# A change to a kernel

A Trainium2 kernel in raw Bass. Each change is traced through the code before it is run; then its result is given, and at the end why.

## The inputs

From the reference program:

~~~python
kernel_name = 'mk_seq_preln_d2_jaxref_r4_0c2a8e'
~~~

The reference program's inputs, by name, type and shape:

~~~text
L0_attn_hidden_states: float32 [16, 512, 256]
L0_attn_Wq: float32 [256, 256]
L0_attn_Wk: float32 [256, 256]
L0_attn_Wv: float32 [256, 256]
L0_attn_Wo: float32 [256, 256]
L0_ffn_w_gate: int32 [768, 256]
L0_ffn_w_up: int32 [768, 256]
L0_ffn_w_down: int32 [256, 768]
L1_attn_norm_g: float32 [256]
L1_attn_norm_b: float32 [256]
L1_attn_f_Win: float32 [1024, 256]
L1_attn_f_convw: float32 [512, 1, 4]
L1_attn_f_convb: float32 [512]
L1_attn_f_Wx: float32 [48, 512]
L1_attn_f_Wdt: float32 [512, 16]
L1_attn_f_bdt: float32 [512]
L1_attn_f_Alog: float32 [512, 16]
L1_attn_f_D: float32 [512]
L1_attn_f_Wout: float32 [256, 512]
L1_attn_b_Win: float32 [1024, 256]
L1_attn_b_convw: float32 [512, 1, 4]
L1_attn_b_convb: float32 [512]
L1_attn_b_Wx: float32 [48, 512]
L1_attn_b_Wdt: float32 [512, 16]
L1_attn_b_bdt: float32 [512]
L1_attn_b_Alog: float32 [512, 16]
L1_attn_b_D: float32 [512]
L1_attn_b_Wout: float32 [256, 512]
L1_ffn_w_gate: float32 [704, 256]
L1_ffn_w_up: float32 [704, 256]
L1_ffn_w_down: float32 [256, 704]
~~~

## The kernel

This version passes the check below. Parts that the changes do not touch are left out, as marked.

~~~python
from contextlib import ExitStack
import concourse.bass as bass
from concourse import mybir
ALU = mybir.AluOpType
ACT = mybir.ActivationFunctionType
AX = mybir.AxisListType
F32 = mybir.dt.float32
BF16 = mybir.dt.bfloat16
I32 = mybir.dt.int32
U32 = mybir.dt.uint32
P = 128
EPS = 1e-5
# ... lines 13 to 21 left out
        self.sem, self.per = sem, per
    def at(self, b, n):
        b, off = b if isinstance(b, tuple) else (b, 0)
        return b * self.per + (off * self.per + n)
def block_kernel(nc, x, Wq, Wk, Wv, Wo, l0_gate, l0_up, l0_down, norm_g, norm_b, mamba, l1_gate, l1_up, l1_down, out):
    B, T, D = x.shape
    NT = T // P
    KD = D // P
    HEADS, HD = 16, 16
    G = 4
    NG = HEADS // G
    FH = l0_gate.shape[0]
    NF = FH // P
    DI, DR = mamba[0]["Wdt"].shape
    NM = DI // P
    NS = mamba[0]["Alog"].shape[1]
# ... lines 38 to 42 left out
    TAPS = mamba[0]["convw"].shape[2]
    PAD = TAPS - 1
# ... lines 45 to 48 left out
    NU = len(UNITS)
    with ExitStack() as ctx:
# ... lines 51 to 54 left out
        ident = sb("ident", [P, P])
# ... lines 56 to 64 left out
        winT = [sb(f"winT{r}", [P, KD, 2 * DI]) for r in range(2)]
        wxT = [sb(f"wxT{r}", [P, NM, P]) for r in range(2)]
        wdtT = sb("wdtT", [P, DI])
        woutT = [sb(f"woutT{r}", [P, NM, D]) for r in range(2)]
# ... lines 69 to 75 left out
        bdt = sb("bdt", [P, 2, NM])
# ... lines 77 to 79 left out
        xM = sb("xM", [P, NT, D])
        xF = sb("xF", [P, NT, D])
        arena_m = sb("arena_m", [P, 14368])
        at = [0]
# ... lines 84 to 88 left out
        hb = [v[:, 0:NM * T].rearrange("p (m t) -> p m t", m=NM) for v in hb_flat]
# ... lines 90 to 94 left out
        zs = carve(arena_m, NM * T, view="p (m t) -> p m t", m=NM)
        yT_flat = carve(arena_m, NT * DI)
        yT = yT_flat.rearrange("p (i d) -> p i d", i=NT)
        expx = yT_flat.rearrange("p (m t) -> p m t", m=NM)
        lnb = hb[1]
        used_m = at[0]
        xnT = sb("xnT", [P, KD, T])
        xd = sb("xd", [P, T])
        bS = sb("bS", [P, 2, T])
        hc = sb("hc", [P, 2, DI])
        Ct = sb("Ct", [P, NT, NS])
        vx = sb("vx", [P, NT, HEADS, 2 * HD])
        arena_a = sb("arena_a", [P, 11776])
        at[0] = 0
# ... lines 109 to 120 left out
        xparts = big.bitcast(BF16)[:, 0:3 * KD * T].rearrange("p (c k t) -> p c k t", c=3, k=KD)
        xrest = xT
# ... lines 123 to 138 left out
        psum = ctx.enter_context(nc.psum_tensor("psum", [P, 8, T], F32))
        MB = [psum[:, i, :] for i in range(4)]
        OB = [psum[:, 4 + i, :] for i in range(4)]
# ... lines 142 to 166 left out
        a_sq = signal("a_sq", NG * NU * G)
# ... lines 168 to 172 left out
        a_on = signal("a_on", NG)
        a_onT_ps = signal("a_onT_ps", KD)
        a_onT = signal("a_onT", KD)
        a_wo = signal("a_wo", 2)
        a_res = signal("a_res", 2)
        f_xT_ps = signal("f_xT_ps", KD)
        f_hi = signal("f_hi", KD)
        f_rest = signal("f_rest", KD)
        f_lo = signal("f_lo", 2)
        f_gu = signal("f_gu", NF)
        f_sg = signal("f_sg", NF)
        f_h = signal("f_h", NF)
# ... lines 185 to 191 left out
        m_up = signal("m_up", 2 * 2 * NM)
        m_z_ps = signal("m_z_ps", 2 * NM)
        m_zs = signal("m_zs", 2 * NM)
        m_conv = signal("m_conv", 2 * PAD * NM)
# ... lines 196 to 199 left out
        m_ct = signal("m_ct", 2)
        m_dt_ps = signal("m_dt_ps", 2 * NM)
        m_sp = signal("m_sp", 2 * (NM + 4))
        m_relu = signal("m_relu", 2 * NM)
# ... lines 204 to 219 left out
        m_yg = signal("m_yg", 2 * NM)
        m_op = signal("m_op", 2 * 2)
        m_res = signal("m_res", 2 * 2)
# ... lines 223 to 234 left out
        at[0] = 0
# ... lines 236 to 242 left out
        at[0] = 0
# ... lines 244 to 248 left out
        for r in range(2):
            for k in range(KD):
                for j0 in range(0, 8, 4):
                    jobs.append(("mamba", [(P, s_win[r][:, j, k * P:(k + 1) * P]) for j in range(j0, j0 + 4)],
                                 winT[r][:, k, j0 * P:(j0 + 4) * P], P))
            jobs.append(("mamba", [(P, s_wx[r][:, m * P:(m + 1) * P]) for m in range(NM)],
                         wxT[r][:, :, :].rearrange("p m c -> p (m c)"), P))
            for k0 in range(0, NM, 2):
                jobs.append(("mamba", [(P, s_wout[r][:, j, k * P:(k + 1) * P]) for k in (k0, k0 + 1) for j in range(KD)],
                             woutT[r][:, k0:k0 + 2, :].rearrange("p k c -> p (k c)"), P))
        jobs.append(("mamba", [(P, s_wdt[:, m, :]) for m in range(NM)], wdtT[:, :], P))
        for s, dst in ((0, gT0), (1, uT0)):
            v = s_flt[s].rearrange("p (j d) -> p j d", j=NF)
            for k in range(KD):
                for j0 in range(0, NF, 3):
                    jobs.append(("cast", [(P, v[:, j, k * P:(k + 1) * P]) for j in range(j0, j0 + 3)],
                                 dst[:, k, j0 * P:(j0 + 3) * P], P))
# ... lines 266 to 269 left out
        for s, dst in ((0, gT1), (1, uT1)):
            v = s_fp4[s].rearrange("p (j d) -> p j d", j=8)
            for k in range(KD):
                for j0 in range(0, 8, 4):
                    dv = dst[:, k, :].rearrange("p (q j) -> p j q", j=8)[:, j0:j0 + 4, :]
# ... lines 275 to 278 left out
            jobs.append(("fp42", [(P, v[:, j, k * P:k * P + w]) for j in range(KD)], dT1[0:w, k, :], P))
        NJ = len(jobs)
        QOPS = QHEAD + QTAIL
        small_loads, mamba_loads = 2 + 2 * 5, 2 * (1 + 2 + 1 + 1)
        BESIDE = [
            (0, "t3", [("q_stat", 0)]),
            (0, 0, [("q_norm", 0)]), (0, 1, [("q_turn", 0), ("a_stat", 0)]), (0, 2, [("q_gu", 0)]), (0, 3, [("q_hid", 0), ("q_gu", 1)]),
# ... lines 286 to 302 stand in the diff
                if name in work and not (isinstance(b, int) and not 0 <= b + ahead < B):
                    work[name](b + ahead if isinstance(b, int) else (b, ahead), k)
        def alone(work, b, fp4):
            for name, k in IN_ORDER:
                if name in work and name.startswith("q_") == fp4:
                    work[name](b, k)
        def back(b, r):
            if r:
                return b, 0
            if not isinstance(b, int):
# ... lines 313 to 319 stand in the diff
        @block.sync
        def _(sp):
            for r in range(2):
                w = mamba[r]
                sp.dma_start(s_win[r], w["Win"].rearrange("(j p) d -> p j d", p=P)).then_inc(loaded["mamba"].sem, 16)
                sp.wait_ge(zero_set.sem, 3)
                sp.dma_start(s_wx[r][0:2 * NS, :], w["Wx"][DR:DR + 2 * NS, :]).then_inc(loaded["mamba"].sem, 16)
# ... lines 327 to 337 left out
            for dst, w in ((wq, Wq), (wk, Wk), (wv, Wv), (wo, Wo)):
                sp.dma_start(dst[:, :, :], w.rearrange("(k p) n -> p k n", p=P)).then_inc(loaded["attn"].sem, 16)
            with nc.allow_non_contiguous_dma(reason="a few kilobytes of vectors"):
                for dst, w in ((ng, norm_g), (nb, norm_b)):
                    sp.dma_start(dst[:, :], w.rearrange("(k p) -> p k", p=P)).then_inc(loaded["small"].sem, 16)
                for r in range(2):
                    w = mamba[r]
                    sp.dma_start(convw[:, r, :, :], w["convw"].rearrange("(m p) o k -> p m (o k)", p=P)).then_inc(loaded["small"].sem, 16)
                    for dst, n in ((convb, "convb"), (bdt, "bdt"), (Dp, "D")):
                        sp.dma_start(dst[:, r, :], w[n].rearrange("(m p) -> p m", p=P)).then_inc(loaded["small"].sem, 16)
# ... lines 348 to 351 left out
            def spread_b(b, r, n):
# ... lines 353 to 355 left out
                elif n >= 2:
                    sp.wait_ge(m_dbu_pool.sem, m_dbu_pool.at(b, NS * r + n - 1))
                    sp.wait_ge(m_dbu_dve.sem, m_dbu_dve.at(b, NS * r + n - 1))
                sp.dma_start(bS[:, c, :], xd[n:n + 1, :].unsqueeze(1).to_broadcast([1, P, T])).then_inc(m_bs[c].sem, 16)
            def sequence(b):
# ... lines 361 to 363 left out
                for n in range(NS):
                    spread_b(b, 0, n)
                if not isinstance(b, int):
                    store((b, -1), b - 1)
                elif b:
                    store(b - 1, b - 1)
                for n in range(NS):
                    spread_b(b, 1, n)
            def store(b, index):
                sp.wait_ge(q_out.sem, q_out.at(b, 2))
                sp.dma_start(y_v[index], xF[:, :, :]).then_inc(y_out.sem, 16)
            sequence(0)
            with sp.Fori(1, B - 1) as b:
                sequence(b)
            sequence(B - 1)
            store(B - 1, B - 1)
            sp.wait_ge(y_out.sem, y_out.at(B - 1, 16))
        @block.gpsimd
        def _(pool):
            pool.memset(ident[:, :], 0.0).then_inc(ones_set.sem, 1)
            pool.wait_ge(ones_set.sem, 1)
            pool.affine_select(out=ident[:, :], in_=ident[:, :], compare_op=ALU.not_equal, fill=1.0, base=0,
                               pattern=[[-1, P]], channel_multiplier=1).then_inc(const_set.sem, 1)
            pool.memset(s_wx[0], 0.0).then_inc(zero_set.sem, 1)
            pool.memset(s_wx[1], 0.0).then_inc(zero_set.sem, 1)
            pool.memset(s_wdt, 0.0).then_inc(zero_set.sem, 1)
            pool.memset(vx[:, :, :, HD:2 * HD], 1.0).then_inc(const_set.sem, 1)
            def causal_mask(b, gu):
                pool.wait_ge(a_sq.sem, a_sq.at(b, G * (gu + 1)))
                apart(pool)
                blocks = len(UNITS[gu % NU])
# ... lines 395 to 406 stand in the diff
                tmp = magic[c][:, 0:cols]
                pool.wait_ge(head.sem, head_done)
                pool.tensor_tensor(x, x, tmp, ALU.add).then_inc(done.sem, 1)
                pool.wait_ge(done.sem, done.at(b, first + 1))
                pool.tensor_tensor(x, x, tmp, ALU.subtract).then_inc(done.sem, 1)
                pool.wait_ge(done.sem, done.at(b, first + 2))
                pool.tensor_tensor(xb, xb, fsc[c][:, 0:nblk].unsqueeze(2).to_broadcast([P, nblk, FP4_BLOCK]),
# ... lines 414 to 420 stand in the diff
                    pool.wait_ge(m_res.sem, m_res.at(b, 0))
                pool.tensor_tensor(xM[:, :, :], xA[:, :, :], xl, ALU.add).then_inc(m_xl.sem, 1)
            def softplus_sum(b, r):
                for c in range(2):
                    pool.wait_ge(m_relu.sem, m_relu.at(b, NM * r + 2 * (c + 1)))
                    pool.wait_ge(m_sp.sem, m_sp.at(b, (NM + 4) * r + 4 * (c + 1)))
                    v = slice(2 * c, 2 * c + 2)
                    pool.tensor_tensor(dt[:, v, :], dt[:, v, :], lnb[:, v, :], ALU.add).then_inc(m_dl.sem, 1)
            def inflow(b, r, n):
                s = NS * r + n
                if n == 0:
                    pool.wait_ge(m_dt.sem, m_dt.at(b, 8 * (r + 1)))
                elif n == 1:
# ... lines 434 to 438 left out
                pool.tensor_tensor(hb[(n + 1) % 2][:, v, :], bS[:, n % 2, :].unsqueeze(1).to_broadcast([P, NM // 2, T]),
                                   du[:, v, :], ALU.mult).then_inc(m_dbu_pool.sem, 1)
            def add_last(b, r, n):
                s = NS * r + n
# ... lines 443 to 448 left out
            def sequence(b):
                for r in range(2):
                    side(work, b, r, "t0")
                    side(work, b, r, "t1")
# ... lines 453 to 472 left out
        def _(act):
# ... lines 474 to 477 left out
            for n in range(1, NJ, 2):
                _, srcs, dst, w = jobs[n]
                act.wait_ge(setup_ps.sem, n + 1)
                src = psum[0:dst.shape[0], n % 8, 0:len(srcs) * w]
                if len(dst.shape) == 3:
                    src = src.rearrange("p (j q) -> p j q", j=len(srcs))
                act.copy(dst, src).then_inc(setup_act.sem, 1)
            act.wait_ge(setup_dve.sem, (NJ + 1) // 2)
            def exponentials():
                act.preload_act_table_set("natural_log_exp_and_others")
# ... lines 488 to 492 left out
            def attn_turn(b, _):
                for k in range(KD):
                    act.wait_ge(a_xT_ps.sem, a_xT_ps.at(b, k + 1))
                    act.copy(xT[:, k, :], OB[2 + k]).then_inc(a_xT.sem, 1)
            def attn_k(b, _):
                for k in range(KD):
                    act.wait_ge(a_k_ps.sem, a_k_ps.at(b, k + 1))
                    act.copy(kT[:, k, :], OB[2 + k]).then_inc(a_k.sem, 1)
            def attn_q(b, _):
                for k in range(KD):
                    act.wait_ge(a_q_ps.sem, a_q_ps.at(b, k + 1))
                    for j in range(G):
                        act.activation(qm[:, k, j, :], OB[2 + k], ACT.Copy, scale=qmask[:, j:j + 1]).then_inc(a_q.sem, 1)
            def attn_sums(b, g):
# ... lines 507 to 509 left out
                act.activation(oT, OB[3], ACT.Identity, bias=epsrow[:, 0:1]).then_inc(a_ot.sem, 1)
            def squares(b, gu, heads):
# ... lines 512 to 514 left out
                for j in heads:
                    w = gu * G + j
                    act.wait_ge(a_s_ps.sem, a_s_ps.at(b, w + 1))
                    act.activation(asq[:, gu % 2, j, 0:n], OB[w % 3][:, 0:n], ACT.Square).then_inc(a_sq.sem, 1)
# ... lines 519 to 522 left out
            def attn_onturn(b, _):
                for k in range(KD):
                    act.wait_ge(a_onT_ps.sem, a_onT_ps.at(b, k + 1))
                    act.copy(xT[:, k, :], OB[k]).then_inc(a_onT.sem, 1)
            def ffn_turn(b, _):
                for k in range(KD):
                    act.wait_ge(f_xT_ps.sem, f_xT_ps.at(b, k + 1))
                    act.copy(xparts[:, 0, k, :], OB[k]).then_inc(f_hi.sem, 1)
            def ffn_gate(b, p):
                for m in (2 * p, 2 * p + 1):
                    act.wait_ge(f_gu.sem, f_gu.at(b, m + 1))
                    if m >= 2:
                        act.wait_ge(f_h.sem, f_h.at(b, m - 1))
                    act.activation(sg[:, m % 2, :], OB[2 * (m % 2)], ACT.Silu, scale=INT8_SCALE).then_inc(f_sg.sem, 1)
                exponentials()
            def fp4_turn(b, _):
                for k in range(KD):
                    act.wait_ge(q_xT_ps.sem, q_xT_ps.at(b, k + 1))
                    act.copy(xT[:, k, :], OB[k]).then_inc(q_xT.sem, 1)
            def fp4_gate(b, i):
                for w in (2 * i, 2 * i + 1):
# ... lines 544 to 546 left out
                    act.activation(sg[:, w % 2, 0:FIH], OB[2 * (w % 2)][:, 0:FIH], ACT.Silu).then_inc(q_sg.sem, 1)
                if i == NT - 1:
                    exponentials()
            def fp4_hturn(b, _):
                for k in range(NI):
                    rows = P if k < NI - 1 else RI
                    act.wait_ge(q_hT_ps.sem, q_hT_ps.at(b, k + 1))
                    act.copy(hqT[0:rows, k, :], OB[k % 4][0:rows, :]).then_inc(q_hT.sem, 1)
            def mamba_turn(b, _):
                for k in range(KD):
                    act.wait_ge(m_xT_ps.sem, m_xT_ps.at(b, k + 1))
                    act.activation(xnT[:, k, :], OB[k], ACT.Identity, scale=ng[:, k:k + 1], bias=nb[:, k:k + 1]).then_inc(m_xT.sem, 1)
            work = {"q_stat": lambda b, _: root(b, 4), "q_turn": fp4_turn, "q_gu": fp4_gate, "q_hturn": fp4_hturn,
                    "a_stat": lambda b, _: root(b, 0), "a_turn": attn_turn, "a_kv": attn_k, "a_q": attn_q,
                    "a_unit": lambda b, gu: squares(b, gu, range(G)), "a_last": attn_last, "a_onturn": attn_onturn,
                    "f_stat": lambda b, _: root(b, 1), "f_turn": ffn_turn, "f_gu": ffn_gate,
                    "m_stat": lambda b, k: root(b, 2 + k), "m_turn": mamba_turn}
            early = {name: work[name] for name in ("a_unit", "a_last", "q_hturn")}
            late = {name: f for name, f in work.items() if name not in early}
            def project(b, r):
                for m in range(NM):
                    act.wait_ge(m_u_ps.sem, m_u_ps.at(b, NM * r + m + 1))
                    src = MB[m][:, ::-1] if r else MB[m]
                    act.copy(upad[:, m, PAD:PAD + T], src).then_inc(m_up.sem, 1)
                    act.activation(u[:, m, :], src, ACT.Identity, scale=convw[:, r, m, PAD:PAD + 1],
                                   bias=convb[:, r, m:m + 1]).then_inc(m_up.sem, 1)
            def convolved(b, r):
# ... lines 574 to 579 stand in the diff
            def softplus(b, r):
                o = (NM + 4) * r
# ... lines 582 to 602 stand in the diff
                    act.wait_ge(m_uT_ps.sem, m_uT_ps.at(b, NT * r + i + 1))
                    act.copy(yT[:, i, :], MB[i]).then_inc(m_y0.sem, 1)
            def decay(b, r, n):
                s = NS * r + n
                for m in range(NM):
                    if n == 0 and m % 2 == 0:
                        act.wait_ge(m_dt.sem, m_dt.at(b, 8 * r + 4 + m + 1))
                        act.wait_ge(m_dz.sem, m_dz.at(b, 2 * r + m // 2 + 1))
                    elif m % 2 == 0:
                        act.wait_ge(m_scan.sem, m_scan.at(b, 2 * (s - 1) + m // 2 + 1))
                    act.activation(dA[:, m, 1:T], dt[:, m, 1:T], ACT.Exp, scale=Aneg[:, r, m, n:n + 1]).then_inc(m_dA.sem, 1)
            def weigh_last(b, r, n):
                s = NS * r + n
                act.wait_ge(m_hT.sem, m_hT.at(b, NT * (s + 1)))
                if n >= 2:
                    act.wait_ge(m_yl.sem, m_yl.at(b, s - 1))
                act.activation(hc[:, n % 2, :], MB[NT - 1], ACT.Copy, scale=Ct[:, NT - 1, n:n + 1]).then_inc(m_hc.sem, 1)
            def sequence(b):
                for r in range(2):
                    project(b, r)
                    side(work, b, r, "t0")
# ... lines 624 to 636 stand in the diff
                    weigh_last(b, r, NS - 1)
                    side(late, b, r, NS - 1)
            exponentials()
            alone(work, 0, False)
            sequence(0)
            with act.Fori(1, B - 1) as b:
                sequence(b)
            sequence(B - 1)
            alone(work, B - 1, True)
        @block.vector
        def _(dve):
            dve.wait_ge(const_set.sem, 2)
            dve.tensor_reduce(epsrow[:, :], ident[:, :].rearrange("p (c d) -> p c d", c=G)[:, :, HD:2 * HD], AX.XY,
                              ALU.add).then_inc(const_set.sem, 1)
            for j in range(G):
                dve.tensor_reduce(qmask[:, j:j + 1],
                                  ident[:, :].rearrange("p (h c) -> p h c", h=2)[:, :, HD * j:HD * (j + 1)], AX.XY,
                                  ALU.add).then_inc(const_set.sem, 1)
            dve.wait_ge(const_set.sem, 3 + G)
            dve.tensor_scalar(epsrow[:, :], epsrow[:, :], EPS, None, ALU.mult).then_inc(const_set.sem, 1)
            dve.tensor_scalar(qmask[:, :], qmask[:, :], HD ** -0.5, None, ALU.mult).then_inc(const_set.sem, 1)
            def quantise(x, rows, cols, tmp, scale, done, base, steps):
# ... lines 659 to 669 left out
                then(dve.tensor_scalar(s, a, 1.0 / FP4_MAX, FP4_MIN_SCALE, ALU.mult, ALU.max))
# ... lines 671 to 702 left out
            for n in range(0, NJ, 2):
                _, srcs, dst, w = jobs[n]
                dve.wait_ge(setup_ps.sem, n + 1)
                src = psum[0:dst.shape[0], n % 8, 0:len(srcs) * w]
                if len(dst.shape) == 3:
                    src = src.rearrange("p (j q) -> p j q", j=len(srcs))
                dve.tensor_copy(dst, src).then_inc(setup_dve.sem, 1)
            dve.wait_ge(setup_act.sem, NJ // 2)
            dve.wait_ge(a_neg.sem, 2)
            def norm_stat(n, b, src):
                st = ln_stat[n]
                for i in range(NT):
                    dve.bn_stats(stats[:, n, i, :], src[:, i, :]).then_inc(st.sem, 1)
# ... lines 716 to 721 left out
            def norm(n, b, src, dst):
                rt, o = ln_root[n], ln_out[n]
                dve.wait_ge(rt.sem, rt.at(b, 2))
                dve.scalar_tensor_tensor(nq[:, n, :], r0[:, n, :], -0.5, r0[:, n, :], ALU.mult, ALU.mult).then_inc(o.sem, 1)
                dve.wait_ge(o.sem, o.at(b, 1))
                dve.tensor_tensor(nq[:, n, :], nq[:, n, :], ve[:, n, :], ALU.mult).then_inc(o.sem, 1)
                dve.wait_ge(o.sem, o.at(b, 2))
                dve.scalar_tensor_tensor(rstd[:, n, :], nq[:, n, :], 1.5, r0[:, n, :], ALU.add, ALU.mult).then_inc(o.sem, 1)
                dve.wait_ge(o.sem, o.at(b, 3))
                for i in range(NT):
                    dve.tensor_scalar(dst[:, i, :], src[:, i, :], mv[:, n, i, 0:1], rstd[:, n, i:i + 1], ALU.subtract,
                                      ALU.mult).then_inc(o.sem, 1)
            def normed(n, b):
                return ln_out[n].at(b, 3 + NT)
            def pair(v, p):
                return v[:, 2 * p:2 * p + 2, :]
# ... lines 738 to 740 left out
            def attn_v(b, _):
                for p in range(2):
                    dve.wait_ge(a_v_ps.sem, a_v_ps.at(b, p + 1))
                    dve.tensor_copy(vx[:, 2 * p:2 * p + 2, :, 0:HD],
                                    OB[p].rearrange("p (i h d) -> p i h d", i=2, h=HEADS)).then_inc(a_v.sem, 1)
            def attn_divide(b, g):
                o = OB[3].rearrange("p (i j c) -> p i j c", i=NT, j=G)
# ... lines 748 to 750 left out
                dve.tensor_tensor(on[:, :, g * G * HD:(g + 1) * G * HD].rearrange("p i (j c) -> p i j c", j=G), o[:, :, :, 0:HD],
                                  rz[:, :, :].unsqueeze(3).to_broadcast([P, NT, G, HD]), ALU.mult).then_inc(a_on.sem, 1)
                dve.wait_ge(a_on.sem, a_on.at(b, g + 1))
# ... lines 754 to 756 left out
            def attn_res(b, _):
                for p in range(2):
                    dve.wait_ge(a_wo.sem, a_wo.at(b, p + 1))
                    dve.tensor_tensor(pair(xA, p), OB[2 + p].rearrange("p (i d) -> p i d", i=2), pair(xA, p),
                                      ALU.add).then_inc(a_res.sem, 1)
                dve.wait_ge(a_res.sem, a_res.at(b, 2))
            def ffn_rest(b, _):
# ... lines 764 to 769 stand in the diff
                    dve.scalar_tensor_tensor(hT[:, m, :], OB[2 * (m % 2) + 1], INT8_SCALE, sg[:, m % 2, :], ALU.mult,
                                             ALU.mult).then_inc(f_h.sem, 1)
            def ffn_res(b, p):
                dve.wait_ge(f_dn.sem, f_dn.at(b, 2 * p + 2))
                x_p = pair(xA, p).rearrange("p i d -> p (i d)")
                dve.scalar_tensor_tensor(x_p, OB[p], INT8_SCALE, x_p, ALU.mult, ALU.add).then_inc(f_out.sem, 1)
            def mamba_stat(b, k):
# ... lines 777 to 787 left out
            def fp4_stat(b, _):
                dve.wait_ge(m_res.sem, m_res.at(b, 4))
                norm_stat(4, b, xF)
            def fp4_norm(b, _):
                if not isinstance(b, int) or b + 1 < B:
                    dve.wait_ge(m_xl.sem, m_xl.at(moved(b, 1), 1))
                norm(4, b, xF, xn)
                dve.wait_ge(ln_out[4].sem, normed(4, b))
                quantise(xn_flat[:, 0:NT * D], P, NT * D, magic[0], fsc[0], q_x, lambda k: q_x.at(b, k), QOPS)
                dve.wait_ge(q_x.sem, q_x.at(b, QOPS))
            def fp4_hidden(b, i):
                for c in range(2):
                    w = 2 * i + c
                    dve.wait_ge(q_sg.sem, q_sg.at(b, w + 1))
                    dve.tensor_tensor(h1[:, i, c * FIH:(c + 1) * FIH], OB[2 * (w % 2) + 1][:, 0:FIH], sg[:, w % 2, 0:FIH],
                                      ALU.mult).then_inc(q_h.sem, 1)
# ... lines 804 to 808 left out
            def fp4_res(b, p):
                dve.wait_ge(q_dn.sem, q_dn.at(b, 2 * p + 2))
                dve.tensor_tensor(pair(xF, p), OB[p].rearrange("p (i d) -> p i d", i=2), pair(xF, p),
                                  ALU.add).then_inc(q_out.sem, 1)
            work = {"q_stat": fp4_stat, "q_norm": fp4_norm, "q_hid": fp4_hidden, "q_res": fp4_res,
                    "a_stat": attn_stat, "a_norm": lambda b, _: norm(0, b, xA, xn), "a_q": attn_v, "a_unit": attn_unit,
                    "a_on": attn_divide, "a_res": attn_res,
                    "f_stat": lambda b, _: norm_stat(1, b, xA), "f_norm": lambda b, _: norm(1, b, xA, xn),
                    "f_rest": ffn_rest, "f_h": ffn_hidden, "f_res": ffn_res, "m_stat": mamba_stat, "m_norm": mamba_norm}
            def project(b, r):
                dve.memset(upad[:, :, 0:PAD], 0.0).then_inc(m_pad.sem, 1)
                dve.wait_ge(m_pad.sem, m_pad.at(b, r + 1))
                for m in range(NM):
                    dve.wait_ge(m_up.sem, m_up.at(b, 2 * (NM * r + m + 1)))
                    for k in range(PAD):
                        if k:
                            dve.wait_ge(m_conv.sem, m_conv.at(b, PAD * (NM * r + m) + k))
                        dve.scalar_tensor_tensor(u[:, m, :], upad[:, m, k:k + T], convw[:, r, m, k:k + 1], u[:, m, :],
# ... lines 827 to 833 stand in the diff
                    dve.wait_ge(m_sp.sem, m_sp.at(b, (NM + 4) * r + 4 * c + 3))
                    dve.tensor_scalar(du[:, v, :], expx[:, v, :], 1.0, -1.0, ALU.add, ALU.add).then_inc(m_dt.sem, 1)
                    dve.wait_ge(m_dt.sem, m_dt.at(b, o + 1))
                    dve.tensor_tensor(du[:, v, :], expx[:, v, :], du[:, v, :], ALU.subtract).then_inc(m_dt.sem, 1)
                dve.wait_ge(m_dt.sem, m_dt.at(b, 8 * r + 4))
            def step_size(b, r, c):
                o, v = 8 * r + 4 + 2 * c, slice(2 * c, 2 * c + 2)
# ... lines 841 to 843 left out
                dve.tensor_tensor(du[:, v, :], dt[:, v, :], u[:, v, :], ALU.mult).then_inc(m_dt.sem, 1)
# ... lines 845 to 848 left out
            def scan(b, r, n):
                s = NS * r + n
                if n == 1:
                    dve.wait_ge(m_uT_ps.sem, m_uT_ps.at(b, NT * (r + 1)))
                elif n:
# ... lines 854 to 856 left out
                dve.tensor_tensor(hb[(n + 1) % 2][:, v, :], bS[:, n % 2, :].unsqueeze(1).to_broadcast([P, NM // 2, T]),
                                  du[:, v, :], ALU.mult).then_inc(m_dbu_dve.sem, 1)
                for c in range(2):
                    v = hb[(n + 1) % 2][:, 2 * c:2 * c + 2, :].rearrange("p m t -> p (m t)")
# ... lines 861 to 865 left out
                    dve.tensor_tensor_scan(v, dA[:, 2 * c:2 * c + 2, :].rearrange("p m t -> p (m t)"), v, 0.0, ALU.mult,
                                           ALU.add).then_inc(m_scan.sem, 1)
            def add_state(b, r, n):
                s = NS * r + n
                if n == 0:
                    dve.wait_ge(m_y0.sem, m_y0.at(b, NT * (r + 1)))
                for i in range(YT):
                    dve.wait_ge(m_hT.sem, m_hT.at(b, NT * s + i + 1))
                    if n:
                        dve.wait_ge(m_y.sem, m_y.at(b, YT * (s - 1) + i + 1))
                    dve.scalar_tensor_tensor(yT[:, i, :], MB[i], Ct[:, i, n:n + 1], yT[:, i, :], ALU.mult,
                                             ALU.add).then_inc(m_y.sem, 1)
            def gate(b, r):
# ... lines 879 to 885 stand in the diff
                if r == 0:
                    dve.wait_ge(m_xl.sem, m_xl.at(b, 1))
# ... lines 888 to 900 stand in the diff
                    side(work, b, r, "t1")
                    softplus(b, r)
                    step_size(b, r, 0)
                    step_size(b, r, 1)
                    if back(b, r):
                        residual(*back(b, r))
                    side(work, b, r, "t2")
                    side(work, b, r, "t3")
                    for n in range(NS):
                        scan(b, r, n)
                        if n:
                            add_state(b, r, n - 1)
                        side(work, b, r, n)
                    add_state(b, r, NS - 1)
            alone(work, 0, False)
            sequence(0)
            with dve.Fori(1, B - 1) as b:
                sequence(b)
            sequence(B - 1)
            gate(B - 1, 1)
            residual(B - 1, 1)
            alone(work, B - 1, True)
        @block.tensor
        def _(pe):
# ... lines 925 to 927 left out
            for n, (what, srcs, dst, w) in enumerate(jobs):
# ... lines 929 to 932 left out
                for c, (rows, src) in enumerate(srcs):
                    ins = pe.transpose(psum[0:src.shape[1], n % 8, c * w:c * w + rows], src, ident[0:rows, 0:rows])
                ins.then_inc(setup_ps.sem, 1)
            pe.wait_ge(const_set.sem, 5 + G)
# ... lines 937 to 939 left out
            def to_features(src, banks, done):
                for k in range(KD):
                    for i in range(NT):
                        ins = pe.transpose(banks[k][:, i * P:(i + 1) * P], src[:, i, k * P:(k + 1) * P], ident[:, :])
                    ins.then_inc(done.sem, 1)
            def attn_turn(b, _):
                pe.wait_ge(ln_out[0].sem, ln_out[0].at(b, 3 + NT))
                if not isinstance(b, int) or b >= 2:
                    pe.wait_ge(q_hT.sem, q_hT.at(moved(b, -2), NI))
                to_features(xn, OB[2:], a_xT_ps)
            def attn_kv(b, _):
# ... lines 951 to 955 left out
                if not isinstance(b, int) or b >= 2:
                    pe.wait_ge(q_out.sem, q_out.at(moved(b, -2), 2))
# ... lines 958 to 969 left out
            def scores(b, gu, heads):
                g, un = divmod(gu, NU)
                ht, rows = g // 2, slice(64 * (g % 2), 64 * (g % 2) + 64)
                for j in heads:
                    w = gu * G + j
                    if w >= 3:
                        pe.wait_ge(a_sq.sem, a_sq.at(b, w - 2))
# ... lines 977 to 981 left out
            def weigh(b, gu):
                g, un = divmod(gu, NU)
                pe.wait_ge(a_mask.sem, a_mask.at(b, gu + 1))
                if un == 0 and g:
                    pe.wait_ge(a_on.sem, a_on.at(b, g))
# ... lines 987 to 997 left out
            def attn_unit(b, gu):
                g, un = divmod(gu, NU)
                if gu == 0:
                    pe.wait_ge(a_v.sem, a_v.at(b, 2))
                    pe.wait_ge(a_q.sem, a_q.at(b, G * KD))
# ... lines 1003 to 1012 left out
            def attn_onturn(b, _):
                pe.wait_ge(a_on.sem, a_on.at(b, NG))
                to_features(on, OB, a_onT_ps)
            def attn_out(b, _):
                pe.wait_ge(a_onT.sem, a_onT.at(b, KD))
                for p in range(2):
# ... lines 1019 to 1022 left out
                    ins.then_inc(a_wo.sem, 1)
# ... lines 1024 to 1026 left out
            def ffn_gate_up(b, p):
                if p == 0:
                    pe.wait_ge(f_lo.sem, f_lo.at(b, 2))
                for m in (2 * p, 2 * p + 1):
                    if m >= 2:
                        pe.wait_ge(f_h.sem, f_h.at(b, m - 1))
# ... lines 1033 to 1037 left out
                    ins.then_inc(f_gu.sem, 1)
            def ffn_down(b, i):
                pe.wait_ge(f_h.sem, f_h.at(b, NF))
# ... lines 1041 to 1069 left out
            def fp4_down(b, i):
                pe.wait_ge(q_hT.sem, q_hT.at(b, NI))
                for k in range(NI):
                    rows = P if k < NI - 1 else RI
                    ins = pe.matmul(OB[i // 2][:, (i % 2) * D:(i % 2 + 1) * D], hqT[0:rows, k, i * P:(i + 1) * P],
                                    dT1[0:rows, k, :], start=(k == 0), stop=(k == NI - 1))
                ins.then_inc(q_dn.sem, 1)
            def mamba_turn(b, _):
                pe.wait_ge(ln_out[3].sem, ln_out[3].at(b, 3 + NT))
                to_features(xnm, OB, m_xT_ps)
            work = {"q_turn": fp4_turn, "q_gu": fp4_gate_up, "q_hturn": fp4_hturn, "q_down": fp4_down,
                    "a_turn": attn_turn, "a_kv": attn_kv, "a_q": attn_q, "a_unit": attn_unit,
                    "m_turn": mamba_turn, "a_last": lambda b, _: weigh(b, NG * NU - 1), "a_on": turn_sums, "a_onturn": attn_onturn, "a_wo": attn_out,
                    "f_turn": ffn_turn, "f_gu": ffn_gate_up, "f_down": ffn_down}
            def project(b, r, prev):
                if r == 0:
                    pe.wait_ge(m_xT.sem, m_xT.at(b, KD))
                for m in range(NM):
                    if prev:
                        pb, pr = prev
                        if m < YT:
                            pe.wait_ge(m_y.sem, m_y.at(pb, YT * (NS * (pr + 1) - 1) + m + 1))
                        else:
                            pe.wait_ge(m_hc.sem, m_hc.at(pb, NS * (pr + 1)))
                    for k in range(KD):
                        ins = pe.matmul(MB[m], winT[r][:, k, m * P:(m + 1) * P], xnT[:, k, :], start=(k == 0), stop=(k == KD - 1))
                    ins.then_inc(m_u_ps.sem, 1)
            def turn_back(prev, b, r):
                pb, pr = prev
                pe.wait_ge(m_y.sem, m_y.at(pb, YT * NS * (pr + 1)))
                pe.wait_ge(m_yl.sem, m_yl.at(pb, NS * (pr + 1)))
                for m in range(NM):
                    if b is not None:
                        pe.wait_ge(m_up.sem, m_up.at(b, 2 * (NM * r + m + 1)))
# ... lines 1104 to 1126 stand in the diff
                for p in range(2):
                    if b is not None:
# ... lines 1129 to 1150 stand in the diff
                    ins.then_inc(m_uT_ps.sem, 1)
            def turn_state(b, r, n):
                s = NS * r + n
                pe.wait_ge(m_scan.sem, m_scan.at(b, 2 * (s + 1)))
                if n == 0:
                    pe.wait_ge(m_y0.sem, m_y0.at(b, NT * (r + 1)))
                for i in range(NT):
                    if n and i < YT:
                        pe.wait_ge(m_y.sem, m_y.at(b, YT * (s - 1) + i + 1))
                    elif n:
                        pe.wait_ge(m_hc.sem, m_hc.at(b, s))
                    for m in range(NM):
                        ins = pe.transpose(MB[i][:, m * P:(m + 1) * P], hb[(n + 1) % 2][:, m, i * P:(i + 1) * P], ident[:, :])
                    ins.then_inc(m_hT.sem, 1)
            def sequence(b):
                for r in range(2):
                    prev = back(b, r)
# ... lines 1168 to 1181 stand in the diff
                            turn_state(b, r, n - 1)
                        side(work, b, r, n)
                    turn_state(b, r, NS - 1)
            alone(work, 0, False)
            sequence(0)
            with pe.Fori(1, B - 1) as b:
                sequence(b)
            sequence(B - 1)
            turn_back((B - 1, 1), None, 0)
            project_out((B - 1, 1), None, 0)
            alone(work, B - 1, True)
_MAMBA = ["Win", "convw", "convb", "Wx", "Wdt", "bdt", "Alog", "D", "Wout"]
_INS = (["L0_attn_hidden_states", "L0_attn_Wq", "L0_attn_Wk", "L0_attn_Wv", "L0_attn_Wo",
# ... lines 1195 to 1197 left out
def kernel(**inputs):
# ... lines 1199 to 1209 left out
    out = nc.dram_tensor("out_0", tuple(x.shape), _mybir.dt.from_np(_np.dtype("float32")), kind="ExternalOutput").ap()
# ... lines 1211 to 1214 left out
~~~

## The check

Each version is built for the chip and then run in the instruction-level simulator with its race detector on. The run must end, and the outputs must be finite and agree with the reference within bounds. A version can fail by a data race, a semaphore race, a deadlock, NaN or inf, wrong values, a read of memory that it has not written, or a refusal by the build. The simulator fills memory that was never written with NaN and refuses most reads of bytes that still belong to an earlier tile. The race detector takes semaphore waits and drains, with what follows from them, as order. Queue order serves between TensorE's matmuls and transposes, except in the row-tile case below; on another engine it does not order a compute instruction's write after an earlier compute instruction's read, whatever the distance. It also counts as data races, when nothing orders them, two engines on one PSUM bank and 32-partition quadrant, reads included; two matmuls from different row tiles of one tiling mode into one bank and quadrant; and two Pool instructions in which different Q7 cores both read or both write the same 16 partitions, the cores being counted from each operand's start partition. A wait on an engine's compute instruction covers its earlier compute instructions. Most reads of SBUF or PSUM bytes last written under another tensor's name are refused, padding included.

## Change 1, to the kernel above

~~~diff
--- before.py
+++ after.py
@@ -286,17 +286,18 @@
             (0, 4, [("q_hid", 1), ("q_gu", 2)]), (0, 5, [("q_hid", 2), ("q_gu", 3)]), (0, 6, [("q_hid", 3), ("a_norm", 0)]),
             (0, 7, [("q_hturn", 0)]), (0, 8, [("q_down", 0), ("q_down", 1), ("a_turn", 0)]),
             (0, 9, [("q_res", 0), ("q_down", 2), ("q_down", 3)]), (0, 10, [("q_res", 1), ("a_kv", 0)]), (0, 11, [("a_q", 0)]),
-            (0, 12, [("a_unit", 0)]), (0, 13, [("a_unit", 1)]), (0, 14, [("a_unit", 2)]), (0, 15, [("a_unit", 3)]),
-            (1, "t0", [("a_unit", 4)]), (1, "t2", [("a_unit", 5)]),
-            (1, 0, [("a_unit", 6), ("a_unit", 7)]), (1, 1, [("a_unit", 8), ("a_unit", 9)]), (1, 2, [("a_unit", 10)]),
-            (1, 3, [("a_unit", 11), ("a_last", 0), ("a_on", 3)]), (1, 4, [("a_onturn", 0)]), (1, 5, [("a_wo", 0)]),
-            (1, 6, [("a_res", 0), ("f_stat", 0)]), (1, 7, [("f_norm", 0), ("f_turn", 0)]), (1, 8, [("f_rest", 0)]),
-            (1, 9, [("f_gu", 0)]), (1, 10, [("f_h", 0), ("f_gu", 1)]), (1, 11, [("f_h", 1), ("f_gu", 2)]),
-            (1, 12, [("f_h", 2), ("f_down", 0), ("f_down", 1)]),
-            (1, 13, [("f_down", 2), ("f_down", 3), ("f_res", 0), ("f_res", 1), ("m_stat", 0)]),
-            (1, 14, [("m_norm", 0), ("m_stat", 1)]), (1, 15, [("m_norm", 1), ("m_turn", 0)]),
+            (0, 13, [("a_unit", 0)]), (0, 14, [("a_unit", 1)]), (0, 15, [("a_unit", 2)]),
+            (1, 0, [("a_unit", 3)]), (1, 1, [("a_unit", 4)]), (1, 2, [("a_unit", 5), ("a_unit", 6)]), (1, 3, [("a_unit", 7)]),
+            (1, 4, [("a_unit", 8), ("a_unit", 9)]), (1, 5, [("a_unit", 10)]),
+            (1, 6, [("a_unit", 11), ("a_last", 0), ("a_on", 3)]), (1, 7, [("a_onturn", 0)]), (1, 8, [("a_wo", 0)]),
+            (1, 9, [("a_res", 0), ("f_stat", 0)]), (1, 10, [("f_norm", 0), ("f_turn", 0)]), (1, 11, [("f_rest", 0), ("f_gu", 0)]),
+            (1, 12, [("f_h", 0), ("f_gu", 1)]), (1, 13, [("f_h", 1), ("f_gu", 2)]),
+            (1, 14, [("f_h", 2), ("f_down", 0), ("f_down", 1), ("f_down", 2), ("f_down", 3), ("f_res", 0), ("f_res", 1), ("m_stat", 0)]),
+            (1, 15, [("m_norm", 0), ("m_stat", 1), ("m_norm", 1), ("m_turn", 0)]),
         ]
         IN_ORDER = [piece for _, _, pieces in BESIDE for piece in pieces]
+        FIRST_UNITS = sum(r == 0 and name == "a_unit" for r, _, pieces in BESIDE for name, _ in pieces)
+        DT_BANK = (1, 3, 2, 0)
         def side(work, b, r, step):
             for name, k in [p for r_, s_, pieces in BESIDE if (r_, s_) == (r, step) for p in pieces]:
                 ahead = -1 if name.startswith("q_") else 1
@@ -313,7 +314,9 @@
                 return (b, -1), 1
             return (b - 1, 1) if b else None
         def moved(b, d):
-            return b + d if isinstance(b, int) else (b[0], b[1] + d)
+            if isinstance(b, int):
+                return b + d
+            return (b[0], b[1] + d) if isinstance(b, tuple) else (b, d)
         def apart(eng):
             eng.sem_inc(passed[eng].sem, 1)
         block = ctx.enter_context(nc.Block())
@@ -395,12 +398,6 @@
                 v = asq[:, gu % 2, :, :].rearrange("p j (c t) -> p j c t", c=2)[:, :, 0:blocks, 0:P]
                 pool.affine_select(out=v, in_=v, compare_op=ALU.is_ge, fill=0.0, base=0,
                                    pattern=[[0, G], [0, blocks], [1, P]], channel_multiplier=-1).then_inc(a_mask.sem, 1)
-            def lower_parts(b, _):
-                pool.wait_ge(f_rest.sem, f_rest.at(b, KD))
-                apart(pool)
-                pool.tensor_copy(xparts[:, 1, :, :], xrest).then_inc(f_lo.sem, 1)
-                pool.wait_ge(f_lo.sem, f_lo.at(b, 1))
-                pool.tensor_tensor(xparts[:, 2, :, :], xrest, xparts[:, 1, :, :], ALU.subtract).then_inc(f_lo.sem, 1)
             def quantise_tail(x, cols, c, b, head, head_done, done, first):
                 nblk = cols // FP4_BLOCK
                 xb = x.rearrange("p (k c) -> p k c", c=FP4_BLOCK)
@@ -414,7 +411,7 @@
                                    ALU.mult).then_inc(done.sem, 1)
             def fp4_hidden(b, i):
                 quantise_tail(h1[:, i, :], FI, i % 2, b, q_hx, q_hx.at(b, QHEAD * (i + 1)), q_hq, QTAIL * i)
-            work = {"a_unit": causal_mask, "f_rest": lower_parts, "q_hid": fp4_hidden}
+            work = {"a_unit": causal_mask, "q_hid": fp4_hidden}
             def start(b):
                 pool.wait_ge(ln_out[3].sem, ln_out[3].at(b, 3 + NT))
                 if back(b, 0):
@@ -574,6 +571,12 @@
                 for m in range(NM):
                     act.wait_ge(m_conv.sem, m_conv.at(b, PAD * (NM * r + m + 1)))
                     act.activation(u[:, m, :], u[:, m, :], ACT.Silu).then_inc(m_u.sem, 1)
+                if back(b, r):
+                    pb, pr = back(b, r)
+                    act.wait_ge(m_yg.sem, m_yg.at(pb, NM * (pr + 1)))
+                for m in range(NM):
+                    act.wait_ge(m_z_ps.sem, m_z_ps.at(b, NM * r + m + 1))
+                    act.activation(zs[:, m, :], OB[m] if m < 3 else MB[3], ACT.Silu).then_inc(m_zs.sem, 1)
                 exponentials()
                 act.wait_ge(m_xd_ps.sem, m_xd_ps.at(b, r + 1))
                 act.copy(xd[:, :], MB[2]).then_inc(m_xd.sem, 1)
@@ -582,21 +585,20 @@
                 for c in range(2):
                     for m in (2 * c, 2 * c + 1):
                         act.wait_ge(m_dt_ps.sem, m_dt_ps.at(b, NM * r + m + 1))
-                        act.activation(expx[:, m, :], MB[m], ACT.Abs, bias=bdt[:, r, m:m + 1]).then_inc(m_sp.sem, 1)
-                        act.activation(dt[:, m, :], MB[m], ACT.Relu, bias=bdt[:, r, m:m + 1]).then_inc(m_relu.sem, 1)
+                        act.activation(expx[:, m, :], MB[DT_BANK[m]], ACT.Abs, bias=bdt[:, r, m:m + 1]).then_inc(m_sp.sem, 1)
+                        act.activation(dt[:, m, :], MB[DT_BANK[m]], ACT.Relu, bias=bdt[:, r, m:m + 1]).then_inc(m_relu.sem, 1)
                     v = slice(2 * c, 2 * c + 2)
                     act.wait_ge(m_sp.sem, m_sp.at(b, o + 4 * c + 2))
                     act.activation(expx[:, v, :], expx[:, v, :], ACT.Exp, scale=-1.0).then_inc(m_sp.sem, 1)
                     act.wait_ge(m_sp.sem, m_sp.at(b, o + 4 * c + 3))
                     act.activation(lnb[:, v, :], expx[:, v, :], ACT.Ln, bias=1.0).then_inc(m_sp.sem, 1)
+            def skip(b, r):
                 act.wait_ge(m_u.sem, m_u.at(b, NM * (r + 1)))
+                if back(b, r):
+                    pb, pr = back(b, r)
+                    act.wait_ge(m_op.sem, m_op.at(pb, 2 * (pr + 1)))
                 for m in range(NM):
                     act.activation(hb[0][:, m, :], u[:, m, :], ACT.Copy, scale=Dp[:, r, m:m + 1]).then_inc(m_uD.sem, 1)
-            def gate(b, r):
-                for m in (2, 3, 0, 1):
-                    act.wait_ge(m_z_ps.sem, m_z_ps.at(b, NM * r + (2, 3, 0, 1).index(m) + 1))
-                    act.activation(zs[:, m, :], MB[m], ACT.Silu).then_inc(m_zs.sem, 1)
-                exponentials()
             def first_term(b, r):
                 act.wait_ge(m_dt.sem, m_dt.at(b, 8 * r + 4))
                 for i in range(NT):
@@ -624,13 +626,14 @@
                     convolved(b, r)
                     side(work, b, r, "t1")
                     softplus(b, r)
+                    skip(b, r)
                     side(work, b, r, "t2")
-                    gate(b, r)
+                    decay(b, r, 0)
                     first_term(b, r)
                     side(work, b, r, "t3")
                     for n in range(NS):
-                        decay(b, r, n)
                         if n:
+                            decay(b, r, n)
                             weigh_last(b, r, n - 1)
                             side(late, b, r, n - 1)
                         side(early, b, r, n)
@@ -764,6 +767,10 @@
                 for k in range(KD):
                     dve.wait_ge(f_hi.sem, f_hi.at(b, k + 1))
                     dve.tensor_tensor(xrest[:, k, :], OB[k], xparts[:, 0, k, :], ALU.subtract).then_inc(f_rest.sem, 1)
+                dve.wait_ge(f_rest.sem, f_rest.at(b, KD))
+                dve.tensor_copy(xparts[:, 1, :, :], xrest).then_inc(f_lo.sem, 1)
+                dve.wait_ge(f_lo.sem, f_lo.at(b, 1))
+                dve.tensor_tensor(xparts[:, 2, :, :], xrest, xparts[:, 1, :, :], ALU.subtract).then_inc(f_lo.sem, 1)
             def ffn_hidden(b, p):
                 for m in (2 * p, 2 * p + 1):
                     dve.wait_ge(f_sg.sem, f_sg.at(b, m + 1))
@@ -827,7 +834,7 @@
                                                  ALU.mult, ALU.add).then_inc(m_conv.sem, 1)
             def turn_c(b, r):
                 dve.wait_ge(m_ct_ps.sem, m_ct_ps.at(b, r + 1))
-                dve.tensor_copy(Ct[:, :, :], MB[3].rearrange("p (i c) -> p i c", i=NT)[:, :, NS:2 * NS]).then_inc(m_ct.sem, 1)
+                dve.tensor_copy(Ct[:, :, :], MB[0].rearrange("p (i c) -> p i c", i=NT)[:, :, NS:2 * NS]).then_inc(m_ct.sem, 1)
             def softplus(b, r):
                 for c in range(2):
                     o, v = 8 * r + 2 * c, slice(2 * c, 2 * c + 2)
@@ -879,7 +886,7 @@
                 for m in range(NM):
                     dve.wait_ge(m_yb.sem, m_yb.at(b, NM * r + m + 1))
                     src = MB[m][:, ::-1] if r else MB[m]
-                    dve.tensor_tensor(zs[:, m, :], src, zs[:, m, :], ALU.mult).then_inc(m_yg.sem, 1)
+                    dve.tensor_tensor(hb[0][:, m, :], src, zs[:, m, :], ALU.mult).then_inc(m_yg.sem, 1)
             def residual(b, r):
                 if r == 1 and (not isinstance(b, int) or b):
                     dve.wait_ge(y_out.sem, y_out.at(b, 0))
@@ -888,13 +895,14 @@
                 for p in range(2):
                     dve.wait_ge(m_op.sem, m_op.at(b, 2 * r + p + 1))
                     dst = xF if r else xM
-                    dve.tensor_tensor(pair(dst, p), MB[p].rearrange("p (i d) -> p i d", i=2), pair(xM, p),
+                    dve.tensor_tensor(pair(dst, p), MB[1 + 2 * p].rearrange("p (i d) -> p i d", i=2), pair(xM, p),
                                       ALU.add).then_inc(m_res.sem, 1)
                 dve.wait_ge(m_res.sem, m_res.at(b, 2 * (r + 1)))
             def sequence(b):
                 for r in range(2):
                     project(b, r)
                     if back(b, r):
+                        dve.wait_ge(m_conv.sem, m_conv.at(b, PAD * NM * (r + 1)))
                         gate(*back(b, r))
                     side(work, b, r, "t0")
                     turn_c(b, r)
@@ -1104,23 +1112,33 @@
                     for i in range(NT):
                         ins = pe.transpose(MB[m][:, i * P:(i + 1) * P], yT[:, i, m * P:(m + 1) * P], ident[:, :])
                     ins.then_inc(m_yb.sem, 1)
+            def project_z(b, r, prev):
+                if r == 1 and (not isinstance(b, int) or b + 1 < B):
+                    pe.wait_ge(a_sq.sem, a_sq.at(moved(b, 1), G * FIRST_UNITS))
+                for m in range(NM):
+                    if m == 3 and prev:
+                        pe.wait_ge(m_yg.sem, m_yg.at(prev[0], NM * (prev[1] + 1)))
+                    elif m == 3:
+                        pe.wait_ge(m_up.sem, m_up.at(b, 2 * NM * (r + 1)))
+                    for k in range(KD):
+                        ins = pe.matmul(OB[m] if m < 3 else MB[3], winT[r][:, k, DI + m * P:DI + (m + 1) * P], xnT[:, k, :],
+                                        start=(k == 0), stop=(k == KD - 1))
+                    ins.then_inc(m_z_ps.sem, 1)
             def low_rank(b, r, prev):
-                if prev:
-                    pe.wait_ge(m_yg.sem, m_yg.at(prev[0], NM * (prev[1] + 1)))
-                else:
-                    pe.wait_ge(m_up.sem, m_up.at(b, 2 * NM * (r + 1)))
                 for m in range(NM):
                     pe.wait_ge(m_u.sem, m_u.at(b, NM * r + m + 1))
                     ins = pe.matmul(MB[2], wxT[r][:, m, :], u[:, m, :], start=(m == 0), stop=(m == NM - 1))
                 ins.then_inc(m_xd_ps.sem, 1)
                 pe.wait_ge(m_xd.sem, m_xd.at(b, r + 1))
                 for i in range(NT):
-                    ins = pe.transpose(MB[3][:, i * P:(i + 1) * P], xd[:, i * P:(i + 1) * P], ident[:, :])
+                    ins = pe.transpose(MB[0][:, i * P:(i + 1) * P], xd[:, i * P:(i + 1) * P], ident[:, :])
                 ins.then_inc(m_ct_ps.sem, 1)
                 for m in range(NM):
+                    if m == 1:
+                        pe.wait_ge(m_zs.sem, m_zs.at(b, NM * (r + 1)))
                     if m == 3:
                         pe.wait_ge(m_ct.sem, m_ct.at(b, r + 1))
-                    pe.matmul(MB[m], wdtT[:, m * P:(m + 1) * P], xd[:, :], start=True, stop=True).then_inc(m_dt_ps.sem, 1)
+                    pe.matmul(MB[DT_BANK[m]], wdtT[:, m * P:(m + 1) * P], xd[:, :], start=True, stop=True).then_inc(m_dt_ps.sem, 1)
             def project_out(prev, b, r):
                 pb, pr = prev
                 pe.wait_ge(m_yg.sem, m_yg.at(pb, NM * (pr + 1)))
@@ -1129,22 +1147,14 @@
                         pe.wait_ge(m_relu.sem, m_relu.at(b, NM * r + p + 1))
                     for i in (2 * p, 2 * p + 1):
                         for m in range(NM):
-                            ins = pe.matmul(MB[p][:, (i % 2) * D:(i % 2 + 1) * D], zs[:, m, i * P:(i + 1) * P], woutT[pr][:, m, :],
+                            ins = pe.matmul(MB[1 + 2 * p][:, (i % 2) * D:(i % 2 + 1) * D], hb[0][:, m, i * P:(i + 1) * P], woutT[pr][:, m, :],
                                             start=(m == 0), stop=(m == NM - 1))
                     ins.then_inc(m_op.sem, 1)
-            def project_z(b, r, prev):
-                for m in (2, 3, 0, 1):
-                    if m >= 2 or not prev:
-                        pe.wait_ge(m_relu.sem, m_relu.at(b, NM * r + m + 1))
-                    else:
-                        pe.wait_ge(m_res.sem, m_res.at(prev[0], 2 * prev[1] + m + 1))
-                    for k in range(KD):
-                        ins = pe.matmul(MB[m], winT[r][:, k, DI + m * P:DI + (m + 1) * P], xnT[:, k, :], start=(k == 0),
-                                        stop=(k == KD - 1))
-                    ins.then_inc(m_z_ps.sem, 1)
-            def first_term(b, r):
+            def first_term(b, r, prev):
                 pe.wait_ge(m_uD.sem, m_uD.at(b, NM * (r + 1)))
-                pe.wait_ge(m_zs.sem, m_zs.at(b, NM * (r + 1)))
+                pe.wait_ge(m_relu.sem, m_relu.at(b, NM * (r + 1)))
+                if prev:
+                    pe.wait_ge(m_res.sem, m_res.at(prev[0], 2 * (prev[1] + 1)))
                 for i in range(NT):
                     for m in range(NM):
                         ins = pe.transpose(MB[i][:, m * P:(m + 1) * P], hb[0][:, m, i * P:(i + 1) * P], ident[:, :])
@@ -1168,14 +1178,14 @@
                     project(b, r, prev)
                     if prev:
                         turn_back(prev, b, r)
+                    project_z(b, r, prev)
                     side(work, b, r, "t0")
                     low_rank(b, r, prev)
                     side(work, b, r, "t1")
                     if prev:
                         project_out(prev, b, r)
                     side(work, b, r, "t2")
-                    project_z(b, r, prev)
-                    first_term(b, r)
+                    first_term(b, r, prev)
                     side(work, b, r, "t3")
                     for n in range(NS):
                         if n:
~~~

### Trace

1. Hunks in order.
- `BESIDE`: `a_unit` 0–2 at (0,13)–(0,15), 3–11 at (1,0)–(1,6); slots "t0", "t1", "t2" are now empty. New `FIRST_UNITS`, `DT_BANK = (1, 3, 2, 0)`.
- `moved`: accepts a bare loop register.
- Pool: `lower_parts` removed (`xparts`, `f_rest`, `f_lo`), with its `work` entry.
- ACT `convolved`: adds a wait on `m_yg` and the z Silu from `OB[0..2]`, `MB[3]` into `zs`.
- ACT `softplus` reads `MB[DT_BANK[m]]`; `skip` is split off with an `m_op` wait; `gate` removed.
- ACT `sequence`: `skip`, then `decay(b, r, 0)` before `first_term`.
- DVE `ffn_rest`: takes over both `f_lo` instructions.
- DVE `turn_c`: reads `MB[0]`.
- DVE `gate`: writes `hb[0]`.
- DVE `residual`: reads `MB[1 + 2 * p]`; `m_conv` wait before `gate`.
- PE: new `project_z`; `low_rank` loses its opening waits, transposes into `MB[0]`, dt into `MB[DT_BANK[m]]`, new `m_zs` wait.
- PE `project_out`: writes `MB[1 + 2 * p]` from `hb[0]`; `first_term` waits `m_relu`, `m_res`.
- PE `sequence`: `project_z` moved before `low_rank`.

2. Numbers. `DT_BANK` has four entries, so NM=4; NT=4; slots 0–15 give NS=16; G=4; twelve units over NG=4 give NU=3. `FIRST_UNITS` = 3, so the r=1 wait is `a_sq.at(b+1, 12)`.

3. `OB[0..2]` at r=1. Are the score banks free when z lands? `squares` reads `OB[w % 3]` for w=0..11 at (0,13)–(0,15), and the wait for 12 covers all of them. DVE read `OB[0]`, `OB[1]` in `attn_v` at (0,11); PE's `attn_unit` at gu=0 waited `a_v` at 2 and `a_q` at `G * KD`. ACT runs `a_unit` as `early` inside r=0, and its lines depend on nothing from r=1, so no cycle. For b=B−1 the slots are skipped; `alone(work, 0, False)` and `m_xT` close that case as in step 4. Later, unit 3 rewrites `OB[12 % 3]` at (1,0), after PE's `m_zs` wait at `NM * (r + 1)` in `low_rank`. Closed.

4. `OB[0..2]` at r=0. The last readers are ACT `mamba_turn` (`OB[k]`, k<KD), covered by `pe.wait_ge(m_xT.sem, m_xT.at(b, KD))` in `project`. DVE `ffn_res` reads `OB[0]`, `OB[1]` before `m_norm` on DVE, and PE's `mamba_turn` waits `ln_out[3]`, which covers the earlier DVE instructions. ACT `ffn_gate` on `OB[2]` precedes `mamba_turn`. The next writer, `q_turn` at (0,1), follows the `m_zs` wait.

5. `MB[3]` for z. With prev, `turn_back` fills it and DVE `gate` reads it; m==3 waits `m_yg` at `NM * (prev[1] + 1)`. Without prev (b=0, r=0) it waits `m_up` at 8. These are the waits removed from `low_rank`, and `project_z` precedes it on PE, so the writes to `MB[2]` and `MB[0]` keep them. The dt write for m=1 goes to `MB[3]` behind `m_zs` at 4(r+1); m=0 goes to `MB[1]`, last read by `gate`; m=2 to `MB[2]` behind `m_xd`; m=3 to `MB[0]` behind `m_ct`. ACT reads by the same map.

6. `zs`. ACT's write for (b,r) waits `m_yg` of prev, the last reader. Is DVE `gate(b, r)`'s read ordered after that write? `gate` waits `m_yb`; PE ran `turn_back` after the `m_zs` wait of the earlier round. Cycle test: ACT waits `m_yg`; DVE `gate` needs `m_conv` and `m_yb`; `turn_back` needs `m_up`, which ACT issued earlier in `project`. No cycle.

7. `hb[0]` as the gate output. Its previous use: scan n=15 uses `hb[(15+1) % 2]` = `hb[0]`, read by `turn_state(15)`, which precedes `turn_back` on PE, so `m_yb` covers it. Pool `inflow(15)` wrote it before the scan; those waits are left out. `hb[0]` is carved from the same arena as `upad` may be; the carve lines are left out, and the new `m_conv` wait covers DVE's own `upad` reads and, through `m_up`, ACT's writes. ACT `skip` overwrites `hb[0]` after `m_op` at `2 * (pr + 1)`, which follows both halves of `project_out`.

8. `project_out` banks. The wait is unchanged: `pe.wait_ge(m_relu.sem, m_relu.at(b, NM * r + p + 1))`. p=0 writes `MB[1]`, read by ACT for m=0 (`DT_BANK[0]` = 1), Abs then Relu: count 1 covers both. p=1 writes `MB[3]`, `DT_BANK[1]` = 3: count 2 matches. ACT meanwhile reads `MB[2]`, `MB[0]`, and DVE `residual` reads `MB[1]`, `MB[3]` after `m_op`: different banks, which satisfies the bank rule of the Trainium skill, "PSUM — Partial Sum Buffer". PE `first_term` overwrites all four after `m_relu` at 4(r+1), `m_res` of prev and `m_uD`.

9. ACT `decay(b, r, 0)` moved earlier. It waits `m_dt` at 8r+5, 8r+7 and `m_dz`, produced by DVE `step_size`, which precedes `residual` and needs `m_sp` through DVE `softplus` and Pool `softplus_sum`. Those come from ACT `softplus`, already issued. Lines 841–843 and 845–848 are left out; nothing printed makes them depend on `m_y0`. `skip` waits `m_op`, which needs `m_yg` and `m_relu` counts 1 and 2, all earlier. The `dA` write after the previous scan(15): `m_dt` comes from later DVE instructions. Table sets: z Silu joins the u Silu before `exponentials()`; Copy, Abs and Relu are fillers per the Trainium skill, "ScalarE: Activation LUTs".

10. Does ACT `xd` copy after z stall? PE: `project_z`, xd matmuls (`m_u`), then `m_xd` wait. ACT: u Silu, z Silu (`m_z_ps` issued before), xd copy. Orders agree.

11. `ffn_rest` on DVE. Waits `f_rest` at KD and `f_lo` at 1 guard the same-engine reads; two increments match `signal("f_lo", 2)`. In slot (1,11) DVE `f_rest` needs `f_hi` from ACT's late (1,10), and PE `f_gu` waits `f_lo` at 2, which also covers DVE's reads of `OB[k]` before gate/up overwrite them. fp32 to bf16 SBUF copy is legal on DVE. The dropped `apart(pool)` only increments.

12. Compressed slots. The list order in `IN_ORDER` is unchanged, so each engine keeps the relative order. In (1,14) PE `f_down` waits `f_h` at NF from DVE's slot 14, which needs ACT late(13), issued in ACT trip n=14 after `weigh_last(13)`; DVE `scan(14)` needs `decay(14)`, issued before. In (1,15) DVE `m_norm` 1 needs ACT `root` late(15), after `weigh_last(15)`, which waits `m_hT` for n=15. PE runs `side(15)` with `m_turn` waiting `ln_out[3]` before `turn_state(b, r, NS - 1)`. The ACT work entry is `"m_stat": lambda b, k: root(b, 2 + k)`, so `("m_stat", 1)` is `root(b, 3)`, a `late` piece. It was at slot 14 and is now at slot 15, after `weigh_last(b, r, NS - 1)`.

13. The cycle, at b=0, r=1. PE `mamba_turn(1)` waits `ln_out[3]` at 3+NT. DVE's `norm` increments it only after `dve.wait_ge(rt.sem, rt.at(b, 2))` on `ln_root[3]`. ACT reaches `root(1, 3)` only past `m_hT.at(0, NT * 32)`, which `turn_state(0, 1, 15)` raises, and that stands behind `mamba_turn` on PE. Its statistics also come from DVE's slot 15. The body of `mamba_norm` is left out; `ln_out[n]` is raised in `norm`, as printed.

14. Weighing. The bank reassignments close on printed waits. The wait cycle PE → DVE → ACT → PE of step 13 holds on every schedule at the end of the first sequence, so a deadlock is forecast.

Verdict before the run: it deadlocks (chance of passing: 4 in 100).

### Result

The version deadlocked.

~~~text
DeadlockException: Deadlock detected!
simulate(): machine quiescent with 29 timeline(s) still parked — deadlock:
  core 0 I-12790: parked on SemWait { wait: SyncWait { sync_type: semaphore, id: 163, ant_name: Some("m_xl"), wait_mode: sem_ge_reg, wait_value: None, wait_reg: Some("SP_tmp_184") }, receive_overhead_ns: 0 }
  core 0 I-2327: parked on SemWait { wait: SyncWait { sync_type: semaphore, id: 192, ant_name: Some("m_hT"), wait_mode: sem_ge_imm, wait_value: Some(128), wait_reg: None }, receive_overhead_ns: 4 }
  core 0 I-5184: parked on SemWait { wait: SyncWait { sync_type: semaphore, id: 127, ant_name: Some("ln_root3"), wait_mode: sem_ge_imm, wait_value: Some(4), wait_reg: None }, receive_overhead_ns: 7 }
  core 0 I-739: parked on SemWait { wait: SyncWait { sync_type: semaphore, id: 194, ant_name: Some("m_hc"), wait_mode: sem_ge_imm, wait_value: Some(32), wait_reg: None }, receive_overhead_ns: 35 }
[cut]
~~~

## Trying a fix

Steps 12 and 13 found it: `ln_root3` at 4 is DVE's `norm(3, 1)`, and `m_hT` at 128 is ACT's `weigh_last(0, 1, 15)`. The fault is `("m_stat", 1)` in slot 15. A repair must issue ACT's root, with `("m_norm", 0)` before it, in slot 14.

~~~diff
--- before.py
+++ after.py
@@ -293,6 +293,7 @@
             (1, 9, [("a_res", 0), ("f_stat", 0)]), (1, 10, [("f_norm", 0), ("f_turn", 0)]), (1, 11, [("f_rest", 0), ("f_gu", 0)]),
             (1, 12, [("f_h", 0), ("f_gu", 1)]), (1, 13, [("f_h", 1), ("f_gu", 2)]),
-            (1, 14, [("f_h", 2), ("f_down", 0), ("f_down", 1), ("f_down", 2), ("f_down", 3), ("f_res", 0), ("f_res", 1), ("m_stat", 0)]),
-            (1, 15, [("m_norm", 0), ("m_stat", 1), ("m_norm", 1), ("m_turn", 0)]),
+            (1, 14, [("f_h", 2), ("f_down", 0), ("f_down", 1), ("f_down", 2), ("f_down", 3), ("f_res", 0), ("f_res", 1), ("m_stat", 0),
+                     ("m_norm", 0), ("m_stat", 1)]),
+            (1, 15, [("m_norm", 1), ("m_turn", 0)]),
         ]
         IN_ORDER = [piece for _, _, pieces in BESIDE for piece in pieces]
~~~

Both roots now follow `weigh_last(14)` on ACT. That needs `turn_state(14)`, which PE reaches after `f_down` and which waits only for `scan(14)` and `add_state(13)`, both before DVE's slot 14. So DVE's `norm` calls and PE's `mamba_turn` can proceed, and `IN_ORDER` is unchanged. The new risk is DVE waiting inside slot 14 for ACT's trip 15; the printed waits close it. A race in later rounds, hidden by the early stop, remains possible. Chance of passing: 83 in 100.

The patched version passed the check.

The run confirms that with `("m_norm", 0)` and `("m_stat", 1)` in slot 14 the wait cycle is gone, and the check found no other fault behind it; the patched version was not run on a chip. The patch cures the fault and gives up only the move of those two pieces. The forecast's "waits only for" is false: `turn_state(14)` also has `pe.wait_ge(m_hc.sem, m_hc.at(b, s))`, met by `weigh_last(13)`, which ACT issues earlier. "The printed waits close it" claims too much: the bodies of `root`, `mamba_stat`, `mamba_norm` and most of Pool's `add_last` are left out, so for those lines only the passing run speaks. "A repair must" is too strong as well: PE's `m_turn` placed after `turn_state(b, r, NS - 1)` would also open this cycle.

## Why change 1 failed

A wait can be met only if the instruction that raises its count does not itself stand behind that wait. Before the change the second root ran in ACT's `late` slot 14, after `weigh_last` for n=14, whose `turn_state` PE issues before its slot 15.

A chip would hang too (not run): the Trainium skill, "Debugging Trainium Hangs", lists unsatisfiable semaphore waits as a cause.

The trace in hindsight. Steps 12 and 13 decided it, by the right cause.

Step 3 is false in "`alone(work, 0, False)` and `m_xT` close that case": at b=B−1, r=1, `project` skips `m_xT` (`if r == 0`), and the `q_` slots of r=0 still use `OB`. The `m_y` and `m_hc` waits in `project` cover those reads.

Step 13 rested on the left-out `mamba_norm` and `root`; the `ln_root3` wait at 4 confirms the link. Steps 7 and 9 rested on left-out lines, step 7 on a guess about `upad`; the patched version keeps those accesses, and the race detector accepted them.

To carry over. When a change repacks pieces into schedule slots, find where each engine runs a slot relative to its main loop (ACT's `late` pieces, PE's trailing `turn_state`). Follow each cross-engine chain inside one slot for a wait cycle, the last slot first.
